# A change to a kernel

A Trainium2 kernel in raw Bass. Each change is traced through the code before it is run; then its result is given, and at the end why.

## The inputs

From the reference program:

~~~python
kernel_name = 'mk_adaln_attn_ffn_d1_seqx_r4_c9ca4f'
~~~

The reference program's inputs, by name, type and shape:

~~~text
x: float32 [4, 512, 512]
fside_BxSxS_0: float32 [4, 512, 512]
cond_512: float32 [4, 128]
L0_cond_w: float32 [512]
L0_cond_u: float32 [512]
L0_attn_ln1_g: float32 [512]
L0_attn_ln1_b: float32 [512]
L0_attn_ln2_g: float32 [512]
L0_attn_ln2_b: float32 [512]
L0_attn_tm_w: float32 [512]
L0_attn_tm_u: float32 [512]
L0_attn_tm_mu_r: float32 [512]
L0_attn_tm_mu_k: float32 [512]
L0_attn_tm_mu_v: float32 [512]
L0_attn_tm_Wr: float32 [512, 512]
L0_attn_tm_Wk: float32 [512, 512]
L0_attn_tm_Wv: float32 [512, 512]
L0_attn_tm_Wout: float32 [512, 512]
L0_attn_cm_mu_r: float32 [512]
L0_attn_cm_mu_k: float32 [512]
L0_attn_cm_Wr: float32 [512, 512]
L0_attn_cm_Wk: float32 [512, 512]
L0_attn_cm_Wv: float32 [512, 512]
L0_cond2_w: float32 [512]
L0_cond2_u: float32 [512]
L0_ffn_gate_w: float32 [32, 512]
L0_ffn_gate_bias: float32 [32]
L0_ffn_fc1_w: float32 [256, 512]
L0_ffn_fc2_w: float32 [512, 256]
L0_ffn_w1: float32 [32, 256, 256]
L0_ffn_w2: float32 [32, 256, 256]
L0_ffn_shared_up_w: float32 [1024, 512]
L0_ffn_shared_down_w: float32 [512, 1024]
~~~

## The kernel

This version passes the check below. Parts that the changes do not touch are left out, as marked.

~~~python
import math
from contextlib import ExitStack
import concourse.bass as bass
from concourse import mybir
F32 = mybir.dt.float32
ALU = mybir.AluOpType
ACT = mybir.ActivationFunctionType
AX = mybir.AxisListType
P = 128
VECTORS = ['cond_w', 'cond2_w', 'cond_u', 'cond2_u', 'tm_u', 'ln1_g', 'ln1_b', 'ln2_g', 'ln2_b',
           'mu_r', 'mu_k', 'mu_v', 'cm_mu_r', 'cm_mu_k']
SQUARES = ['Wr', 'Wk', 'Wv', 'Wout', 'cWr', 'cWk', 'cWv']
# ... lines 13 to 17 left out
class Steps:
    def __init__(self, eng, sem):
        self.eng, self.sem, self.base, self.n = eng, sem, 0, 0
# ... lines 21 to 23 left out
    def wait(self):
        self.eng.wait_ge(self.sem, self.base + self.n)
    def rebase(self, base):
        self.base, self.n = base, 0
def build(nc, A):
    B, C, T = A['xT'].shape
    K = C // P
    E = A['gateT'].shape[1]
    LAT = A['fc1T'].shape[1]
    KL = LAT // P
    INTER = A['w1T'].shape[2]
    KI = INTER // P
# ... lines 36 to 38 left out
    NT = B * TT
    G = 4
    EG = E // G
    TOPG, TOPK = 2, 8
    SLOT_BLOCKS = -(-((B * T * TOPK + E * (P - 1)) // P) // 4) * 4
    assert T == 512 and C == 512 and B == 4 and K == 4
    ROW = LAT + 24
    AT_W, AT_POS, AT_TOKEN = LAT, LAT + TOPK, LAT + 2 * TOPK
    RING = 4
    slots_in = nc.dram_tensor("slots_in", [SLOT_BLOCKS, P, ROW], F32).ap()
    sums = [nc.dram_tensor(f"sums{r}", [B * T + P, LAT], F32).ap() for r in range(RING)]
    xs_dram = nc.dram_tensor("xs_scratch", [B, C, T], F32).ap()
    ctx = ExitStack()
    with ctx:
# ... lines 53 to 56 left out
        def place(*dims):
            n = math.prod(dims)
            at = top[0]
            top[0] += (n + 7) // 8 * 8
            assert top[0] <= limit, (top[0], limit)
            v = arena[:, at:at + n]
            if len(dims) == 1:
                return v
            names = 'abcd'[:len(dims)]
            return v.rearrange(f"p ({' '.join(names)}) -> p {' '.join(names)}",
                               **{c: d for c, d in zip(names, dims)})
# ... lines 68 to 81 left out
        over_rest, floors, log_rest, bonus_b, caps = (place(2, K, B) for _ in range(5))
        ini = place(2, 2)
        MIXES = ['mu_r', 'mu_k', 'mu_v', 'cm_mu_r', 'cm_mu_k']
        mix_columns = place(3, len(MIXES), K)
        MUG, RESTG, FIRSTB = (mix_columns[:, n] for n in range(3))
# ... lines 87 to 125 left out
        ZEROS, ZEROED = 20, 2 * RING
# ... lines 127 to 136 left out
        def dcol_of(table, it):
            return table[:, it['w'], it['k'], bass.ds(it['b'], 1)]
        def column(table, name, k):
            return table[:, MIXES.index(name), k:k + 1]
        def mixed(which):
            return (MIXES[:3], (MR, MK, MV)) if which == 1 else (MIXES[:2:-1], (NK, NR))
        def squares(which, b):
            return MR if which == 1 and b != 1 else NR
        def bank(n):
            return psum[:, n, :]
        S = {n: sem(n) for n in '''
            params_loaded ones_ready cond_summed cond_ready rest_ready log_exp columns_ready
            keys_clipped keys_exp bonus_exp ev_ready euv_ready fwd_done bwd_done den_ready num_ready inv_ready scaled_by_inv fin_done
            gates_ready
            k_loaded0 k_loaded1
            first_x_loaded xa_loaded sigx_ready y_tile
            z1_ready sq1_ready mean1_done var1_done rs1_ready norm1_ready own1_ready mix1_ready
            z2_ready sq2_ready mean2_done var2_done rs2_ready norm2_ready own2_ready mix2_ready mix_columns shifts_ready
            r_mm k_mm v_mm o_mm r2_mm k2_mm v2_mm
            r_evac k_evac v_evac o_evac r2_evac k2_evac k2_ready v2_evac
            x_summed
            xnew_ready xnew_sig xs_ready xs_stored0 xs_stored1
            dve_step act_step sp_settled
            up_loaded down_loaded down_step fg_loaded bias_loaded fg_mm logits_copied rows_copied sig_ready
# ... lines 161 to 167 stand in the diff
        xs_in = [sem(f"xs_in{b}") for b in range(B - 2)]
        y_added = [sem(f"y_added{r}") for r in range(RING)]
        sums_loaded = [[sem(f"sums_loaded{b}_{r}") for r in range(RING)] for b in range(B)]
        def item(i, half, b, k, w, par):
            return dict(i=i, half=half, b=b, k=k, w=w, par=par, prev=None)
        first_items = [item(k, k // 2, 0, k, 0, k % 2) for k in range(K)]
        ORDER = [(1, 0)] + [(0, k) for k in range(K)] + [(1, k) for k in range(1, K)]
        def body_items(b):
            return [item(8 * b + j, 4 * b + j // 2, b - 1 if w else b + 1, k, w, j % 2)
                    for j, (w, k) in enumerate(ORDER)]
        second_items = [item(K + k, (K + k) // 2, 1, k, 0, k % 2) for k in range(K)]
        last_items = [item(8 * (B - 1) + j, 4 * (B - 1) + j // 2, B - 2 + j // K, j % K, 1, j % 2) for j in range(8)]
        def view(dram, b):
            return dram[b].rearrange("(k p) t -> p k t", p=P)
        NB = SLOT_BLOCKS
        NP = NB // 2
        top[0] = kept
        W1 = place(E, KL, INTER)
        top[0] = kept
        XS = place(B, K, T)
        UPW = place(K, SH)
        DOWNW = place(KS, C)
        assert top[0] == kept + E * KL * INTER
        region2 = top[0]
        W2 = place(E, KI, LAT)
# ... lines 193 to 195 left out
        FG = place(K, LAT + E)
        BIAS = place(E)
        SC = place(NT, E)
        assert top[0] <= region2 + K * T
        SB, SEL, EQ, PRE, RM, CW = (place(NT, E) for _ in range(6))
# ... lines 201 to 206 left out
        COL, INC = (place(E, NT) for _ in range(2))
        RM2 = place(E, NT)
        MANY = place(E, NT)
        NBK, ENDB, START = (place(E) for _ in range(3))
        EBL = place(NB, E)
        EQ3 = arena[:, top[0] - NB * E:top[0] - NB * E + NT * TOPK * E]\
            .rearrange("p (n j e) -> p n j e", n=NT, j=TOPK)
# ... lines 214 to 217 left out
        assert top[0] <= end2, (top[0], end2)
        top[0] = kept
        YB = place(B, RING, TT, LAT)
        assert top[0] <= region2
        top[0] = region2
        YL = place(2, KL, T)
        YR = place(NT, LAT)
        assert top[0] <= end2
        top[0] = end2
        HS = place(KS, T)
        hs_end = top[0]
        assert top[0] <= at_keys
        top[0] = at_keys
        XLR = place(NT, ROW)
        rings_end = top[0]
        IDENT = place(P)
        POS = place(NT, TOPK)
        POSU = POS.bitcast(mybir.dt.uint32)
        TOKEN = place(NT)
        SLOT = place(NB)
        EB = place(NB)
        EBU = EB.bitcast(mybir.dt.uint32)
        DEST = place(NB)
        DESTU = DEST.bitcast(mybir.dt.uint32)
        WS = place(NB)
        EQW = place(2, 2, TOPK)
        FC2 = place(KL, C)
        DOWNT = place(2, C)
# ... lines 246 to 253 stand in the diff
        XGB = place(4, 2, ROW)
        assert top[0] <= rings_end
        top[0] = after
        def ld(sp, dst, name):
            return sp.dma_start(dst, A[name].rearrange("(k p) d -> p k d", p=P))
        def pair(dram, i):
            return dram[bass.ds(2 * i, 2)].rearrange("c p d -> p c d")
        def xg_load(sp, i, q, h):
            if not (isinstance(i, int) and i < 4):
                sp.wait_ge(S['t1_mm'], i - 3)
                sp.wait_ge(S['meta_ready'], i - 3)
                sp.sem_inc(S['sp_settled'], 1)
            sp.dma_start(XGB[:, q], pair(slots_in, i)).then_inc(S[f'xg_loaded{q}'], 16)
        def stored(b):
            return 16 * (2 * b + 3)
        def front_done(eng):
            for q in range(2):
                eng.wait_ge(S[f'xs_stored{q}'], stored(B - 3))
            eng.wait_ge(S['xs_ready'], 4 * B)
        def part2_early_sp(sp, bs):
            if 0 in bs:
                sp.wait_ge(S['v_mm'], 4 * B)
                ld(sp, FG[:, :, 0:LAT], 'fc1T').then_inc(S['fg_loaded'], 16)
                ld(sp, FG[:, :, LAT:], 'gateT').then_inc(S['fg_loaded'], 16)
                sp.dma_start(BIAS, A['bias'].partition_broadcast(P)).then_inc(S['bias_loaded'], 16)
# ... lines 279 to 282 left out
        def part2_sp(sp):
# ... lines 284 to 287 left out
            sp.dma_start(DOWNT, down[:, KS - 2:]).then_inc(S['down_loaded'], 16)
            w1 = A['w1T'].rearrange("e (k p) i -> p e k i", p=P)
            w2 = A['w2T'].rearrange("e (k p) i -> p e k i", p=P)
            quarter = E // 4
            sp.wait_ge(S['routed'], 2)
# ... lines 293 to 296 left out
            def load_w1(e, n):
                sp.dma_start(W1[:, e:e + n], w1[:, e:e + n]).then_inc(S['w1_loaded'], 16)
# ... lines 299 to 301 left out
            load_w1(E - 2, 2)
# ... lines 303 to 311 left out
            for k in range(0, KS - 2, 2):
                sp.wait_ge(S['down_step'], (KS - 1) * (B - 1) + k + 2)
                load_w1(E - KS + k, 2)
            sp.wait_ge(S['scattered'], 16 * NT * TOPK)
            for i in range(4):
                xg_load(sp, i, i, 0)
            with sp.Fori(0, NP // 4 - 1) as h:
# ... lines 319 to 323 left out
            for r in range(RING):
                sp.wait_ge(y_added[r], 16 * (NB // RING))
                if r == 0:
                    sp.wait_ge(S['m1_mm'], NP)
                load_sums(0, r)
            for b in range(1, B):
                for r in range(RING):
# ... lines 331 to 336 left out
        def reached(g):
            groups = NT * TOPK // 4
            order = [of for of, _ in stream()]
            first = len(order) // 6
            done = order[:first + (len(order) - first - 2) * g // groups]
            return done.count('up'), done.count('down')
        def part3_pool(pool):
            front_done(pool)
            pool.wait_ge(S['v2_mm'], 4 * B)
            pool.memset(IDENT, 0.0)
            pool.memset(STRICT, 1.0).then_inc(S['ident_ready'], 1)
            pool.wait_ge(S['ident_ready'], 1)
            pool.affine_select(out=IDENT, in_=IDENT, compare_op=ALU.not_equal, fill=1.0, base=0,
                               pattern=[[-1, P]], channel_multiplier=1)
            pool.affine_select(out=STRICT, in_=STRICT, compare_op=ALU.is_gt, fill=0.0, base=0,
                               pattern=[[1, P]], channel_multiplier=-1)
            pool.iota(JCOL, pattern=[[P, NT]], base=0, channel_multiplier=0, allow_small_or_imprecise_dtypes=True)
            pool.iota(TOKEN, pattern=[[P, NT]], base=0, channel_multiplier=1, allow_small_or_imprecise_dtypes=True)
            pool.iota(SLOT, pattern=[[P, NB]], base=1, channel_multiplier=1, allow_small_or_imprecise_dtypes=True)
            pool.iota(ICOL, pattern=[[1, NB]], base=0, channel_multiplier=0,
                      allow_small_or_imprecise_dtypes=True).then_inc(S['ident_ready'], 1)
            pool.wait_ge(S['routed'], 1)
# ... lines 359 to 361 left out
            for n in range(NT):
                if n % TT == 0:
                    pool.wait_ge(S['weighed'], n // TT + 1)
                for j in range(TOPK):
                    if j % 4 == 0:
                        ups, downs = reached((n * TOPK + j) // 4)
# ... lines 368 to 370 left out
                        elif downs:
                            pool.wait_ge(S['down_mm'], K * (downs // KS))
                    pool.indirect_dma_start(rows_in, bass.IndirectOffsetOnAxis(ap=POSU[:, n, j:j + 1], axis=0),
                                            XLR[:, n], None).then_inc(S['scattered'], 16)
            pool.wait_ge(S['scattered'], 16 * TOPK * NT)
            pool.wait_ge(S['sums_zeroed'], 16 * ZEROED)
            for i in range(NP):
                pool.wait_ge(S['y_copied'], i + 1)
                pool.wait_ge(S['meta_ready'], i + 1)
                for c in range(2):
                    g = 2 * i + c
                    if g >= RING:
                        pool.wait_ge(y_added[g % RING], 16 * (g // RING))
                    pool.indirect_dma_start(sums[g % RING], bass.IndirectOffsetOnAxis(ap=DESTU[:, g:g + 1], axis=0),
                                            YO[:, i % 4, c], None, compute_op=ALU.add)\
                        .then_inc(y_added[g % RING], 16)
# ... lines 387 to 397 left out
        def fg_tiles(pe, tiles):
            for n in tiles:
# ... lines 400 to 403 left out
                    pe.wait_ge(*((xs_in[b], 16) if b < B - 2 else (S['xs_ready'], 4 * b + 4)))
                if n == EARLY:
                    pe.wait_ge(S['v2_evac'], 4 * B)
                if 6 <= n < AHEAD:
                    pe.wait_ge(S['rows_copied'], n - 5)
                    pe.wait_ge(S['logits_copied'], n - 5)
                if n == AHEAD:
                    pe.wait_ge(S['r2_evac'], 4 * B)
                if n == NT - 1:
                    pe.wait_ge(S['rows_copied'], AHEAD + 1)
                    pe.wait_ge(S['logits_copied'], AHEAD + 1)
                for k in range(K):
                    ins = pe.matmul(bank(FG_BANK[n])[:, 0:LAT + E], XS[:, b, k, tt * P:(tt + 1) * P], FG[:, k],
                                    start=(k == 0), stop=(k == K - 1))
                ins.then_inc(S['fg_mm'], 1)
        def logits(act, tiles):
            for n in tiles:
                act.wait_ge(S['fg_mm'], n + 1)
                act.activation(SC[:, n], bank(FG_BANK[n])[:, LAT:LAT + E], ACT.Copy).then_inc(S['logits_copied'], 1)
        def rows(dve, tiles):
            for n in tiles:
                dve.wait_ge(S['logits_copied'], n + 1)
                dve.tensor_copy(XLR[:, n, 0:LAT], bank(FG_BANK[n])[:, 0:LAT]).then_inc(S['rows_copied'], 1)
        def part2_pe(pe):
            def product(out, w, x, m, kt):
                for k in range(kt):
                    ins = pe.matmul(out, w[:, k, m * P:(m + 1) * P], x[k], start=(k == 0), stop=(k == kt - 1))
                return ins
            def up(n):
                b, m = divmod(n, KS)
                if n == 0:
                    pe.wait_ge(S['up_loaded'], 16)
                if m == 0 and b < B - 2:
                    pe.wait_ge(xs_in[b], 16)
                if n >= 2:
                    pe.wait_ge(S['up_relu'], n - 1)
                product(bank(n % 2), UPW, [XS[:, b, k] for k in range(K)], m, K).then_inc(S['up_mm'], 1)
            def down(n):
                b, k = divmod(n, KS)
                pe.wait_ge(S['up_ready'], n // 2 + 1)
                if n == 0:
                    pe.wait_ge(S['down_loaded'], 32)
                for m in range(K):
                    if k == 0 and b:
                        pe.wait_ge(S['down_evac'], K * (b - 1) + m + 1)
                    ins = pe.matmul(bank(DOWN_BANK[m]), (DOWNW[:, k] if k < KS - 2 else DOWNT[:, k - KS + 2])[:, m * P:(m + 1) * P], HS[:, k],
                                    start=(k == 0), stop=(k == KS - 1))
                    if k == KS - 1:
                        ins.then_inc(S['down_mm'], 1)
                if k < KS - 1:
                    ins.then_inc(S['down_step'], 1)
            fg_tiles(pe, range(AHEAD, NT))
            def ranks():
                pe.wait_ge(S['selected'], 1)
                pe.wait_ge(S['ident_ready'], 2)
                pe.matmul(bank(5), STRICT, SEL.rearrange("p n e -> p (n e)"), start=True, stop=True)
                pe.matmul(bank(6), ones, SEL.rearrange("p n e -> p (n e)"), start=True, stop=True)\
                  .then_inc(S['ranked'], 1)
            for of, n in stream():
                if of == 'up':
                    up(n)
                else:
                    if n == 0:
                        pe.wait_ge(S['rows_copied'], NT)
                    down(n)
                if of == 'up' and n == 5:
                    ranks()
            def experts(i):
                return [nc.values_load(EBU[0:1, bass.ds(2 * i + c, 1)], engines=(mybir.EngineType.PE,), min_val=0,
                                       max_val=E - 1, skip_runtime_bounds_check_because="the routing caps it")
                        for c in range(2)]
            def t1(i, q, h):
                pe.wait_ge(S[f'xg_loaded{q}'], 16 * h + 16)
                if not (isinstance(i, int) and i < 2):
                    pe.wait_ge(S['xT_copied'], i - 1)
                for c in range(2):
                    for k in range(KL):
                        ins = pe.transpose(bank(q % 2)[:, (c * KL + k) * P:(c * KL + k + 1) * P],
                                           XGB[:, q, c, k * P:(k + 1) * P], IDENT)
# ... lines 483 to 512 stand in the diff
            def four(h, first, last):
                known = {}
                for q in range(4):
                    def at(f, d, *more):
                        f(4 * h + q + d, (q + d) % 4, h + (q + d) // 4, *more)
                    if not (last and q > 2):
                        known[q + 1] = experts(4 * h + q + 1)
                    if q < 2 and not (first and q == 0):
                        known[q - 1] = experts(4 * h + q - 1)
                    if not (last and q > 1):
# ... lines 523 to 529 stand in the diff
            pe.wait_ge(S['up_relu'], KS * B)
            t1(0, 0, 0)
            t1(1, 1, 0)
            pe.wait_ge(S['down_evac'], K * B)
            pe.wait_ge(S['w1_loaded'], 16 * 8)
            pe.wait_ge(S['w2_loaded'], 64)
            m1(0, 0, 0, experts(0))
            four(0, True, False)
            with pe.Fori(1, NP // 4 - 1) as h:
                four(h, False, False)
            four(NP // 4 - 1, False, True)
            m2(NP - 1, 3, NP // 4 - 1, experts(NP - 1))
            def latent(b):
                pe.wait_ge(S['combined'], b + 1)
                if b >= 2:
                    pe.wait_ge(S['yT_ready'], KL * (b - 1))
                for k in range(KL):
                    for tt in range(TT):
                        ins = pe.transpose(bank(3 + 2 * (b % 2) + k)[:, tt * P:(tt + 1) * P],
                                           YR[:, b * TT + tt, k * P:(k + 1) * P], IDENT)
                    ins.then_inc(S['yT_mm'], 1)
            def fc2(b, between):
                pe.wait_ge(S['yT_ready'], KL * (b + 1))
                for m in range(K):
                    if b:
                        pe.wait_ge(S['out_ready'], 4 * (b - 1) + m + 1)
                    product(bank((7, 0, 1, 2)[m]), FC2, [YL[:, b % 2, k] for k in range(KL)], m, KL)\
# ... lines 557 to 559 left out
            pe.wait_ge(S['y_copied'], NP)
            pe.wait_ge(S['fc2_loaded'], 16)
            latent(0)
            for b in range(B):
                fc2(b, lambda: latent(b + 1) if b + 1 < B else None)
        def part2_act(act, step):
            logits(act, range(EARLY, NT))
            front_done(act)
            act.wait_ge(S['logits_copied'], NT)
            act.activation(SC, SC, ACT.Sigmoid).then_inc(S['sig_ready'], 1)
            def shared(b):
                for m in range(KS):
                    n = KS * b + m
                    act.wait_ge(S['up_mm'], n + 1)
                    if b and m < KS - 1:
                        act.wait_ge(S['down_step'], (KS - 1) * (b - 1) + m + 1)
                    elif b:
                        act.wait_ge(S['down_mm'], K * b)
                    act.activation(HS[:, m], bank(n % 2), ACT.Relu).then_inc(S['up_relu'], 1)
                    if m % 2:
                        act.wait_ge(S['up_relu'], n + 1)
                        act.activation(HS[:, m - 1:m + 1], HS[:, m - 1:m + 1], ACT.Square).then_inc(S['up_ready'], 1)
            shared(0)
            shared(1)
            shared(2)
# ... lines 585 to 612 stand in the diff
            four(0, True, False)
            four(1, False, False)
            with act.Fori(2, NP // 4 - 1) as h:
                four(h, False, False)
            four(NP // 4 - 1, False, True)
            result(NP - 1, 3, NP // 4 - 1)
            for b in range(B):
                for k in range(KL):
                    act.wait_ge(S['yT_mm'], KL * b + k + 1)
                    if k == 0 and b >= 2:
                        act.wait_ge(S['fc2_mm'], 4 * (b - 1))
                    act.activation(YL[:, b % 2, k], bank(3 + 2 * (b % 2) + k), ACT.Copy).then_inc(S['yT_ready'], 1)
        def part2_dve(dve, step):
            def did(ins):
                step.did(ins)
                step.wait()
            rows(dve, range(AHEAD, NT))
            front_done(dve)
            dve.memset(XLR[:, :, LAT:ROW], 0.0)
            dve.memset(LOWER, 0.0)
            dve.memset(RM, 1.0)
            dve.memset(MANY, 1.0)
            did(dve.memset(RM2, 1.0))
            for g in range(1, G):
                dve.memset(LOWER[:, g, 0:g], 1.0)
            dve.memset(RM2[:, :, 0], 0.0)
            did(dve.memset(RM[:, :, 0], 0.0))
            dve.wait_ge(S['sig_ready'], 1)
            dve.wait_ge(S['bias_loaded'], 16)
            bias = BIAS.rearrange("p (o e) -> p o e", o=1).to_broadcast([P, NT, E])
# ... lines 643 to 648 left out
            own = GS.rearrange("p n (g o) -> p n g o", o=1).to_broadcast([P, NT, G, G])
            other = GS.rearrange("p n (o g) -> p n o g", o=1).to_broadcast([P, NT, G, G])
            dve.tensor_tensor(RK, other, own, ALU.is_gt)
            did(dve.tensor_tensor(RE, other, own, ALU.is_equal))
            low = LOWER.rearrange("p (o g) h -> p o g h", o=1).to_broadcast([P, NT, G, G])
# ... lines 654 to 658 left out
            spread = lambda v: v.rearrange("p n (g o) -> p (n g) o", o=1).to_broadcast([P, NT * G, EG])
# ... lines 660 to 664 left out
            eighth = T8[:, :, TOPK - 1:TOPK].to_broadcast([P, NT, E])
# ... lines 666 to 670 left out
            did(dve.tensor_scalar(CNT, CNT, -1.0, float(TOPK), ALU.mult, ALU.add))
            over = lambda v: v.rearrange("p (n o) -> p n o", o=1).to_broadcast([P, NT, E])
# ... lines 673 to 680 left out
            did(dve.tensor_scalar(COL, bank(6).rearrange("p (n e) -> p e n", n=NT), float(C), None, ALU.mult))
            did(dve.tensor_tensor_scan(flat(INC), flat(RM2), flat(COL), 0.0, ALU.mult, ALU.add))
            total = INC[:, :, NT - 1:NT].to_broadcast([P, E, NT])
            ramp = JCOL.rearrange("p (o j) -> p o j", o=1).to_broadcast([P, E, NT])
# ... lines 685 to 691 left out
            did(dve.tensor_tensor(INC, INC, START.rearrange("p (e o) -> p e o", o=1).to_broadcast([P, E, NT]), ALU.add))
            did(dve.tensor_tensor(SB, bank(5).rearrange("p (n e) -> p n e", n=NT), INC.rearrange("p e n -> p n e"), ALU.add))
            did(dve.tensor_tensor(SB, SB, SEL, ALU.mult))
            PLACES = XLR[:, :, AT_POS:AT_POS + TOPK]
# ... lines 696 to 698 left out
            dve.tensor_scalar(POSU, PLACES, -1.0, None, ALU.add).then_inc(S['routed'], 1)
            did(dve.tensor_tensor(CW, SEL, SC, ALU.mult))
            did(dve.tensor_reduce(TOT, CW, AX.X, ALU.add))
            did(dve.reciprocal(TOT, TOT))
            did(dve.tensor_scalar(TOT, TOT, ROUTED_SCALE, None, ALU.mult))
            did(dve.tensor_tensor(CW, CW, over(TOT), ALU.mult))
            def weigh(g):
                of = slice(TT * g, TT * (g + 1))
                slot_rows = SB[:, of].rearrange("p n (o e) -> p n o e", o=1).to_broadcast([P, TT, TOPK, E])
                eight = PLACES[:, of].rearrange("p n (j o) -> p n j o", o=1).to_broadcast([P, TT, TOPK, E])
                shares = CW[:, of].rearrange("p n (o e) -> p n o e", o=1).to_broadcast([P, TT, TOPK, E])
                did(dve.tensor_tensor(EQ3[:, of], slot_rows, eight, ALU.is_equal))
                did(dve.tensor_tensor(EQ3[:, of], EQ3[:, of], shares, ALU.mult))
                dve.tensor_reduce(XLR[:, of, AT_W:AT_W + TOPK], EQ3[:, of], AX.X, ALU.add).then_inc(S['weighed'], 1)
            for g in range(B):
                weigh(g)
            ends = ENDB.rearrange("p (o e) -> p o e", o=1).to_broadcast([P, NB, E])
            dve.wait_ge(S['weighed'], NT // TT)
            did(dve.tensor_tensor(EBL, ends, ICOL.rearrange("p (i o) -> p i o", o=1).to_broadcast([P, NB, E]), ALU.is_le))
            did(dve.tensor_reduce(EBF, EBL, AX.X, ALU.add))
            dve.tensor_scalar(EBU, EBF, float(E - 1), None, ALU.min).then_inc(S['routed'], 1)
            down(dve, 0)
            down(dve, 1)
            down(dve, 2)
            down(dve, 3)
            def xT(i, q, h):
                dve.wait_ge(S['t1_mm'], i + 1)
                if not (isinstance(i, int) and i < 2):
                    dve.wait_ge(S['m1_mm'], i - 1)
                dve.tensor_copy(XTB[:, q % 2].rearrange("p c k s -> p (c k s)"), bank(q % 2)).then_inc(S['xT_copied'], 1)
            def meta(i, q):
                mine = bass.ds(2 * i, 2)
                places = SLOT[:, mine].rearrange("p (c o) -> p c o", o=1).to_broadcast([P, 2, TOPK])
                step.did(dve.tensor_tensor(EQW[:, q % 2], XGB[:, q, :, AT_POS:AT_POS + TOPK], places, ALU.is_equal))
                dve.tensor_copy(DESTU[:, mine].rearrange("p (c o) -> p c o", o=1), XGB[:, q, :, AT_TOKEN:AT_TOKEN + 1])
                step.wait()
                step.did(dve.tensor_tensor(EQW[:, q % 2], EQW[:, q % 2], XGB[:, q, :, AT_W:AT_W + TOPK], ALU.mult))
                step.wait()
# ... lines 737 to 747 stand in the diff
                        xT(4 * h + q + 2, (q + 2) % 4, h + (q + 2) // 4)
                        meta(4 * h + q + 2, (q + 2) % 4)
                    if not (last and q > 2):
                        hidden(4 * h + q + 1, (q + 1) % 4, h + (q + 1) // 4)
            xT(0, 0, 0)
            meta(0, 0)
            xT(1, 1, 0)
            meta(1, 1)
            hidden(0, 0, 0)
            four(0, False)
            at, one = step.base + step.n, 2 * 4
            with dve.Fori(1, NP // 4 - 1) as h:
                step.rebase(at + one * (h - 1))
                four(h, False)
                assert step.n == one, step.n
            step.rebase(at + one * (NP // 4 - 2))
            four(NP // 4 - 1, True)
            def combine(b):
                whole = YR[:, b * TT:(b + 1) * TT]
                for r in range(2):
                    dve.wait_ge(sums_loaded[b][r], 16)
                step.did(dve.tensor_tensor(whole, YB[:, b, 0], YB[:, b, 1], ALU.add))
                dve.wait_ge(sums_loaded[b][2], 16)
                step.wait()
                step.did(dve.tensor_tensor(whole, whole, YB[:, b, 2], ALU.add))
                dve.wait_ge(sums_loaded[b][3], 16)
                step.wait()
                dve.tensor_tensor(whole, whole, YB[:, b, 3], ALU.add).then_inc(S['combined'], 1)
            def out(b):
                for m in range(K):
                    dve.wait_ge(S['fc2_mm'], 4 * b + m + 1)
                    dve.tensor_tensor(XN[:, b, m], XN[:, b, m], bank((7, 0, 1, 2)[m]), ALU.add).then_inc(S['out_ready'], 1)
            combine(0)
            combine(1)
            out(0)
            combine(2)
            out(1)
            combine(3)
            out(2)
            out(3)
        def down_tile(dve, b, m):
            n = K * b + m
            dve.wait_ge(S['down_mm'], n + 1)
            dve.tensor_tensor(XN[:, b, m], XN[:, b, m], bank(DOWN_BANK[m]), ALU.add).then_inc(S['down_evac'], 1)
# ... lines 792 to 796 left out
        def _(sp):
# ... lines 798 to 809 left out
            def load_x(b):
# ... lines 811 to 813 left out
                sp.dma_start(XA, view(A['xT'], b)).then_inc(S['xa_loaded'], 16)
# ... lines 815 to 818 left out
            def zero_slots(z):
                per = SLOT_BLOCKS // ZEROS
                sp.dma_start(slots_in[bass.ds(z * per, per)].rearrange("i p d -> p i d"),
                             ZROW.rearrange("p (o d) -> p o d", o=1).to_broadcast([P, per, ROW]))\
                  .then_inc(S['slots_zeroed'], 16)
            def zero_sums(r, half):
                tiles = (slice(0, NT // 2), slice(NT // 2, NT + 1))[half]
                sp.dma_start(sums[r].rearrange("(i p) d -> p i d", p=P)[:, tiles],
                             ZROW[:, 0:LAT].rearrange("p (o d) -> p o d", o=1).to_broadcast([P, tiles.stop - tiles.start, LAT]))\
# ... lines 828 to 830 left out
            def iteration(b, prev, nxt, items, following):
                for n, it in enumerate(items):
# ... lines 833 to 854 left out
            sp.dma_start(XF, view(A['xT'], 0)).then_inc(S['first_x_loaded'], 16)
# ... lines 856 to 870 left out
        def _(pool):
# ... lines 872 to 889 left out
            def slots(items, following, b=None, gates={}, adds=False):
                for n, it in enumerate(items):
# ... lines 892 to 913 left out
            def add_x(b):
                pool.wait_ge(S['z2_ready'], b + 1)
                whole = XN[:, bass.ds(b, 1)].rearrange("p o k t -> p (o k) t")
                pool.dma_start(whole, view(A['xT'], b), accum_op=ALU.add).then_inc(S['x_summed'], 16)
            pool.wait_ge(S['zero_ready'], 1)
            pool.iota(ZROW[:, AT_TOKEN:AT_TOKEN + 1], pattern=[[0, 1]], base=B * T, channel_multiplier=1,
# ... lines 920 to 930 left out
        def _(act):
# ... lines 932 to 936 left out
            step.did(act.activation(wexp, wexp, ACT.Exp, scale=-1.0))
            act.wait_ge(S['cond_summed'], 1)
            act.activation(tf, bank(7)[:, 0:B], ACT.Sigmoid).then_inc(S['cond_ready'], 1)
# ... lines 940 to 944 left out
            def post(it):
# ... lines 946 to 948 left out
                step.did(act.activation(INV, F[:, par, 1], ACT.Ln, scale=dcol_of(rest, it)))
                step.wait()
                act.activation(INV, INV, ACT.Exp, scale=-1.0, bias=dcol_of(log_rest, it)).then_inc(S['inv_ready'], 1)
# ... lines 952 to 955 left out
            def gate_r(b, m):
                act.wait_ge(S['gates_ready'], 4 * b + m)
                act.wait_ge(S['r_mm'], 4 * b + m + 1)
                act.activation(SRt, bank(RKV[m % 2][0]), ACT.Sigmoid).then_inc(S['r_evac'], 1)
            def gate_k(b, m):
                act.wait_ge(S['k_mm'], 4 * b + m + 1)
                act.activation(SKt, bank(RKV[m % 2][1]), ACT.Sigmoid, bias=tmu[:, m:m + 1]).then_inc(S['k_evac'], 1)
# ... lines 963 to 965 left out
            def square(which, b):
                act.wait_ge(S[f'z{which}_ready'], b + 1)
                dst = squares(which, b)
                act.activation(dst, H, ACT.Square).then_inc(S[f'sq{which}_ready'], 1)
            def rsqrt(which, b):
# ... lines 971 to 973 left out
                act.activation(RS, RS, ACT.Exp, scale=-0.5).then_inc(S[f'rs{which}_ready'], 1)
            act.wait_ge(S['mix_columns'], len(MIXES))
            act.wait_ge(S['shifts_ready'], 1)
            def own(which, b, only=None):
                for n, (name, out) in enumerate(zip(*mixed(which))):
# ... lines 979 to 986 left out
                    for k in range(K):
                        if n == 0 and k % 2 == 0:
                            act.wait_ge(S[f'norm{which}_ready'], 2 * b + k // 2 + 1)
                        act.activation(out[:, k], H[:, k], ACT.Identity, scale=column(MUG, name, k),
# ... lines 991 to 1000 left out
            def receptance2(b, m):
                act.wait_ge(S['r2_mm'], 4 * b + m + 1)
                act.activation(R2S[:, m], bank(mix_banks(b)['r2'][m]), ACT.Sigmoid).then_inc(S['r2_evac'], 1)
            def key2(b, m):
                act.wait_ge(S['k2_mm'], 4 * b + m + 1)
                act.activation(K2S[:, m], bank(mix_banks(b)['k2'][m]), ACT.Relu).then_inc(S['k2_evac'], 1)
                if m % 2:
                    act.wait_ge(S['k2_evac'], 4 * b + m + 1)
                    act.activation(K2S[:, m - 1:m + 1], K2S[:, m - 1:m + 1], ACT.Square).then_inc(S['k2_ready'], 1)
            def sig_new(b):
                for m in range(K):
# ... lines 1012 to 1014 left out
                    act.activation(xs_out(b, m), XN[:, bass.ds(b, 1), m].rearrange("p o t -> p (o t)"), ACT.Sigmoid).then_inc(S['xnew_sig'], 1)
# ... lines 1016 to 1071 left out
            act.activation(bonus_b, log_rest, ACT.Exp, scale=-1.0).then_inc(S['log_exp'], 1)
# ... lines 1073 to 1116 left out
        def _(dve):
# ... lines 1118 to 1124 left out
            for n, name in enumerate(MIXES):
# ... lines 1126 to 1156 left out
            step.did(dve.tensor_scalar(caps, scratch32, math.exp(KEY_CAP), None, ALU.mult))
# ... lines 1158 to 1163 left out
            bonus = vec[:, 2:4].rearrange("p w (k o) -> p w k o", o=1).to_broadcast([P, 2, K, B])
            dve.tensor_tensor(bonus_b, bonus, log_rest, ALU.subtract).then_inc(S['columns_ready'], 1)
            def xn(b, m):
                return XN[:, bass.ds(b, 1), m].rearrange("p o t -> p (o t)")
            def xn_all(b):
                return XN[:, bass.ds(b, 1)].rearrange("p o k t -> p (o k) t")
# ... lines 1170 to 1174 left out
            def fwd(it):
# ... lines 1176 to 1179 left out
                d = dcol_of(DECAY, it).to_broadcast([P, T])
# ... lines 1181 to 1186 left out
            def back(it, n):
                par = it['par']
                d = dcol_of(DECAY, it).to_broadcast([P, T])
                return dve.tensor_tensor_scan(F[:, par, n, ::-1], d, F[:, par, n, ::-1],
                                              ini[:, par, n:n + 1], ALU.mult, ALU.add)
            def bonus_den(it):
# ... lines 1193 to 1195 left out
                step.did(dve.scalar_tensor_tensor(F[:, par, 1], EU[:, par], dcol_of(caps, it), F[:, par, 1],
# ... lines 1197 to 1200 left out
            def bonus_num(it):
# ... lines 1202 to 1204 left out
                dve.scalar_tensor_tensor(EUV, EU[:, par], dcol_of(caps, it), KV[:, par], ALU.min, ALU.mult)\
                   .then_inc(S['euv_ready'], 1)
            def fin(it):
                i, k, par = it['i'], it['k'], it['par']
                dve.wait_ge(S['scaled_by_inv'], i + 1)
                last = it['b'] >= B - 2
                if it['w'] and not last and k >= 2:
                    dve.wait_ge(S['k2_mm'], 4 * it['b'] + 4)
                if it['w'] and last:
# ... lines 1214 to 1230 left out
            def product(b, m):
                dve.wait_ge(S['gates_ready'], 4 * b + m + 1)
                dve.wait_ge(S['v_mm'], 4 * b + m + 1)
                dve.tensor_tensor(PROD[:, m], PROD[:, m], bank(RKV[m % 2][2]), ALU.mult).then_inc(S['v_evac'], 1)
            def y_stage(b, ks=range(K)):
                for k in ks:
# ... lines 1237 to 1240 left out
                    ins = dve.scalar_tensor_tensor(xn(b, k), sig, out_scale[:, bass.ds(b, 1)], xn(b, k),
                                                   ALU.mult, ALU.mult)
                    ins.then_inc(S['y_tile'], 1)
            def residual(b, m):
                dve.wait_ge(S['o_mm'], 4 * b + m + 1)
                dve.tensor_tensor(xn(b, m), xn(b, m), bank(O_BANK[m]), ALU.add).then_inc(S['o_evac'], 1)
            def center(which, b):
                dve.wait_ge(S[f'mean{which}_done'], b + 1)
                mean = psum[:, 5:6, :].to_broadcast([P, K, T])
                dve.tensor_tensor(H, xn_all(b), mean, ALU.subtract).then_inc(S[f'z{which}_ready'], 1)
            def normalise(which, b, between=lambda: None):
# ... lines 1252 to 1260 left out
                rs = RS.rearrange("p (o t) -> p o t", o=1).to_broadcast([P, half, T])
# ... lines 1262 to 1264 left out
            def mixes(which, b, between=lambda n: None):
                names, outs = mixed(which)
                for n, (name, out) in enumerate(zip(names, outs)):
# ... lines 1268 to 1271 left out
                    first = FIRSTB[:, MIXES.index(name)].rearrange("p (k o) -> p k o", o=1)
                    ins = dve.tensor_tensor(out[:, :, 0:1], out[:, :, 0:1], first, ALU.add)
                    ins.then_inc(S[f'mix{which}_ready'], 1)
                    between(n)
            def final_a(b, m):
                dve.wait_ge(S['v2_mm'], 4 * b + m + 1)
                dve.wait_ge(S['r2_evac'], 4 * b + m + 1)
                dve.tensor_tensor(R2S[:, m], R2S[:, m], bank(mix_banks(b)['v2'][m]), ALU.mult).then_inc(S['v2_evac'], 1)
# ... lines 1280 to 1283 left out
            def x_side(b, m):
                dve.wait_ge(S['xnew_sig'], 4 * b + m + 1)
                dve.wait_ge(S['fin_done'], side_made(b, m))
                dve.scalar_tensor_tensor(xs_out(b, m), xs_out(b, m), out_scale[:, bass.ds(b, 1)], side(b, m),
# ... lines 1288 to 1294 left out
            def chain(items, following):
                for n, it in enumerate(items):
# ... lines 1297 to 1384 left out
        def _(pe):
# ... lines 1386 to 1391 left out
            pe.matmul(bank(7)[:, 0:B], ones, condT, start=True, stop=True).then_inc(S['cond_summed'], 1)
            pe.wait_ge(S['ones_ready'], 2)
            def xn(b):
                return XN[:, bass.ds(b, 1)].rearrange("p o k t -> p (o k) t")
# ... lines 1396 to 1411 left out
            def rkv(b, m, between={}):
                later = b > 0
                for n, (name, src, done, evac) in enumerate((('Wr', MR, 'r_mm', 'r_evac'), ('Wk', MK, 'k_mm', 'k_evac'),
# ... lines 1415 to 1423 left out
                    product(bank(RKV[m % 2][n]), W[name], src, m, K, S[done])
                    if n in between:
                        between[n]()
            def o_proj(b):
# ... lines 1428 to 1430 left out
                for m in range(K):
# ... lines 1432 to 1436 left out
                    product(bank(O_BANK[m]), W['Wout'], PROD, m, K, S['o_mm'])
            def k2(b):
                last = b == B - 1
# ... lines 1440 to 1443 left out
                for m in range(K):
                    if last and m < 3:
                        pe.wait_ge(S['rows_copied'], AHEAD - 2 + m)
                        pe.wait_ge(S['logits_copied'], AHEAD - 2 + m)
                    if not last:
                        pe.wait_ge(S['k_evac'], 4 * b + (7 if m < 2 else 8))
                    product(bank(mix_banks(b)['k2'][m]), W['cWk'], NK, m, K, S['k2_mm'])
            def r2(b):
                pe.wait_ge(S['mix2_ready'], 2 * b + 2)
                for m in range(K):
# ... lines 1454 to 1457 left out
                    product(bank(mix_banks(b)['r2'][m]), W['cWr'], NR, m, K, S['r2_mm'])
            def v2(b, m):
# ... lines 1460 to 1463 left out
                product(bank(mix_banks(b)['v2'][m]), W['cWv'], K2S, m, K, S['v2_mm'])
# ... lines 1465 to 1483 left out
            turn(bank(0), 4)
            var(1, 0)
            pe.wait_ge(S['rs1_ready'], 1)
            turn(bank(3), 4)
# ... lines 1488 to 1504 left out
def kernel(**inputs):
# ... lines 1506 to 1513 left out
    arrays = {
        'xT': f['x'].transpose(0, 2, 1), 'fT': f['fside_BxSxS_0'].transpose(0, 2, 1), 'condT': f['cond_512'].T,
# ... lines 1516 to 1531 left out
~~~

## The check

Each version is built for the chip and then run in the instruction-level simulator with its race detector on. The run must end, and the outputs must be finite and agree with the reference within bounds. A version can fail by a data race, a semaphore race, a deadlock, NaN or inf, wrong values, a read of memory that it has not written, or a refusal by the build. The simulator fills memory that was never written with NaN and refuses most reads of bytes that still belong to an earlier tile.

## Change 1, to the kernel above

~~~diff
--- before.py
+++ after.py
@@ -161,7 +161,7 @@
             selected ranked routed ident_ready slots_zeroed sums_zeroed zero_ready scattered
             weighed up_mm up_relu up_ready down_mm down_evac w1_loaded w2_loaded
             xg_loaded0 xg_loaded1 xg_loaded2 xg_loaded3 meta_ready
-            t1_mm xT_copied m1_mm h_relu h_ready t2_mm hT_copied m2_mm y_copied
+            t1_mm xT_copied m1_mm h_relu h_ready m2_mm y_copied
             combined yT_mm yT_ready fc2_loaded fc2_mm out_ready out_stored0
             '''.split()}
         w_loaded = {n: sem("loaded_" + n) for n in SQUARES}
@@ -246,8 +246,7 @@
         after = top[0]
         top[0] = end2
         XTB = place(2, 2, KL, P)
-        HB = place(2, 2, INTER)
-        HTB = place(2, 2, KI, P)
+        HTB = place(4, 2, KI, P)
         assert top[0] <= hs_end
         YO = place(4, 2, LAT)
         assert top[0] >= hs_end
@@ -483,30 +482,23 @@
                 ins.then_inc(S['t1_mm'], 1)
             def m1(i, q, h, e):
                 pe.wait_ge(S['xT_copied'], i + 1)
-                if not (isinstance(i, int) and i < 2):
-                    pe.wait_ge(S['h_relu'], i - 1)
+                if not (isinstance(i, int) and i < 4):
+                    pe.wait_ge(S['h_relu'], i - 3)
                 for c in range(2):
-                    for k in range(KL):
-                        ins = pe.matmul(bank(2 + q % 2)[:, c * INTER:(c + 1) * INTER], XTB[:, q % 2, c, k],
-                                        W1[:, bass.ds(e[c], 1), k].rearrange("p o i -> p (o i)"),
-                                        start=(k == 0), stop=(k == KL - 1))
+                    w = W1[:, bass.ds(e[c], 1)].rearrange("p o k i -> p (o k) i")
+                    for m in range(KI):
+                        for k in range(KL):
+                            ins = pe.matmul(bank(2 + q)[:, (c * KI + m) * P:(c * KI + m + 1) * P],
+                                            w[:, k, m * P:(m + 1) * P], XTB[:, q % 2, c, k],
+                                            start=(k == 0), stop=(k == KL - 1))
                 ins.then_inc(S['m1_mm'], 1)
-            def t2(i, q, h):
+            def m2(i, q, h, e):
                 pe.wait_ge(S['h_ready'], i + 1)
-                if not (isinstance(i, int) and i < 2):
-                    pe.wait_ge(S['hT_copied'], i - 1)
-                for c in range(2):
-                    for k in range(KI):
-                        ins = pe.transpose(bank(4 + q % 2)[:, (c * KI + k) * P:(c * KI + k + 1) * P],
-                                           HB[:, q % 2, c, k * P:(k + 1) * P], IDENT)
-                ins.then_inc(S['t2_mm'], 1)
-            def m2(i, q, h, e):
-                pe.wait_ge(S['hT_copied'], i + 1)
                 if not (isinstance(i, int) and i < 2):
                     pe.wait_ge(S['y_copied'], i - 1)
                 for c in range(2):
                     for k in range(KI):
-                        ins = pe.matmul(bank(6 + q % 2)[:, c * LAT:(c + 1) * LAT], HTB[:, q % 2, c, k],
+                        ins = pe.matmul(bank(6 + q % 2)[:, c * LAT:(c + 1) * LAT], HTB[:, q, c, k],
                                         W2[:, bass.ds(e[c], 1), k].rearrange("p o i -> p (o i)"),
                                         start=(k == 0), stop=(k == KI - 1))
                 ins.then_inc(S['m2_mm'], 1)
@@ -523,7 +515,6 @@
                         at(t1, 2)
                     if not (last and q > 2):
                         at(m1, 1, known[q + 1])
-                    at(t2, 0)
                     if not (first and q == 0):
                         at(m2, -1, known[q - 1])
             pe.wait_ge(S['routed'], 2)
@@ -585,28 +576,24 @@
             shared(3)
             def relu(i, q, h):
                 act.wait_ge(S['m1_mm'], i + 1)
-                if not (isinstance(i, int) and i < 2):
-                    act.wait_ge(S['t2_mm'], i - 1)
-                act.activation(HB[:, q % 2].rearrange("p c i -> p (c i)"), bank(2 + q % 2), ACT.Relu)\
+                if not (isinstance(i, int) and i < 4):
+                    act.wait_ge(S['m2_mm'], i - 3)
+                act.activation(HTB[:, q].rearrange("p c k s -> p (c k s)"), bank(2 + q), ACT.Relu)\
                    .then_inc(S['h_relu'], 1)
-            def hT(i, q, h):
-                act.wait_ge(S['t2_mm'], i + 1)
-                if not (isinstance(i, int) and i < 2):
-                    act.wait_ge(S['m2_mm'], i - 1)
-                act.activation(HTB[:, q % 2].rearrange("p c k s -> p (c k s)"), bank(4 + q % 2), ACT.Copy)\
-                   .then_inc(S['hT_copied'], 1)
             def result(i, q, h):
                 act.wait_ge(S['m2_mm'], i + 1)
+                act.wait_ge(S['meta_ready'], i + 1)
                 if not (isinstance(i, int) and i < 4):
                     for c in range(2):
                         act.wait_ge(y_added[(2 * q + c) % RING], 32 * h + 16 * (q // 2) - 16)
-                act.activation(YO[:, q].rearrange("p c d -> p (c d)"), bank(6 + q % 2), ACT.Copy)\
-                   .then_inc(S['y_copied'], 1)
+                for c in range(2):
+                    ins = act.activation(YO[:, q, c], bank(6 + q % 2)[:, c * LAT:(c + 1) * LAT], ACT.Copy,
+                                         scale=WS[:, bass.ds(2 * i + c, 1)])
+                ins.then_inc(S['y_copied'], 1)
             def four(h, first, last):
                 for q in range(4):
                     if not (last and q > 2):
                         relu(4 * h + q + 1, (q + 1) % 4, h + (q + 1) // 4)
-                    hT(4 * h + q, q, h)
                     if not (first and q == 0):
                         result(4 * h + q - 1, (q + 3) % 4, h - (q == 0))
             relu(0, 0, 0)
@@ -737,11 +724,8 @@
                 dve.tensor_reduce(WS[:, mine], EQW[:, q % 2], AX.X, ALU.add).then_inc(S['meta_ready'], 1)
             def hidden(i, q, h):
                 dve.wait_ge(S['h_relu'], i + 1)
-                dve.wait_ge(S['meta_ready'], i + 1)
-                for c in range(2):
-                    ins = dve.scalar_tensor_tensor(HB[:, q % 2, c], HB[:, q % 2, c], WS[:, bass.ds(2 * i + c, 1)],
-                                                   HB[:, q % 2, c], ALU.mult, ALU.mult)
-                ins.then_inc(S['h_ready'], 1)
+                both = HTB[:, q].rearrange("p c k s -> p (c k s)")
+                dve.tensor_tensor(both, both, both, ALU.mult).then_inc(S['h_ready'], 1)
             def four(h, last):
                 for q in range(4):
                     if not (last and q > 1):
~~~

### Trace

1. The hunks, in order.
 - Semaphore list: `t2_mm` and `hT_copied` go.
 - Space: `HB = place(2, 2, INTER)` goes; `HTB` grows from `place(2, 2, KI, P)` to `place(4, 2, KI, P)`.
 - PE: `m1` takes W1 as stationary and XTB as moving operand, writes `bank(2 + q)` (2 to 5), and waits on `h_relu` at i-3. `t2` goes. `m2` waits on `h_ready` and reads `HTB[:, q, c, k]`.
 - PE `four`: `at(t2, 0)` goes.
 - ACT: `relu` writes `HTB[:, q]` and waits on `m2_mm` at i-3. `hT` goes. `result` waits on `meta_ready` and does two Copies with `scale=WS[...]`.
 - DVE: `hidden` squares `HTB[:, q]` in place; its `meta_ready` wait goes.

2. Sizes. `t1` puts 2·KL blocks of 128 columns in one bank, and the old `m1` put 2·INTER columns there. A bank holds 512 fp32, so LAT and INTER are at most 256. With INTER=256 and KI=2, the old HB (2·2·256 = 1024 floats) plus HTB (2·2·2·128 = 1024) come to 2048 floats. The new HTB is 4·2·2·128 = 2048. Since INTER = KI·P, the sums agree for any KI, so the `hs_end` asserts and YO's address do not move.

3. Does `m1` compute the transposed hidden rows? A matmul gives `lhsT.T @ rhs`. `w[:, k, m*P:(m+1)*P]` is [latent 128, inter 128] and `XTB[:, q % 2, c, k]` is [latent 128, slots 128], so the output is [inter block m, slots], summed over k. It lands at column (c·KI+m)·128: offsets 0, 128, 256, 384, which fill the bank. `HTB[:, q]` flattened as `(c k s)` has block (c, k=m) at the same offset, so `relu` copies straight. `m2` takes `HTB[:, q, c, k]` as [inter, slots] against W2 [inter, LAT], giving [slots, LAT]. The layout holds.

4. Four accumulation groups share a bank. The Trainium skill's PSUM page says that the first matmul's flag clears written-bits over the whole bank, and that a second group open at once loses its sum. Here k is the inner loop: each (c, m) group ends before the next starts. The later start clears only bits, not data, and no closed group accumulates again.

5. Weighting. The old form was (h·ws·h) W2, the new one is ws·((h·h) W2). WS is indexed by slot. In the transposed HTB the partition is the inter index, so the scale could not stay there; in `bank(6 + q % 2)` the partition is the slot again, so `WS[:, bass.ds(2 * i + c, 1)]` as a per-partition scale is the right axis. The values agree up to rounding. A zeroed slot gives zero either way.

6. Is the scale operand legal? The ScalarE page says that an ACTIVATE takes scale as an immediate or a per-partition pointer, with SBUF or PSUM operands. `dcol_of(rest, it)` is already a per-partition pointer scale on ACT. Copy needs a closer look: the skill says only that id 128/129 functions get special operand handling, not that they refuse a pointer scale. A plain scaled copy is an operation of this engine, and bias stays immediate. A small risk of refusal remains.

7. The stationary operand now has a runtime offset: `W1[:, bass.ds(e[c], 1)]`, formerly on the moving side. The rearrange `p o k i -> p (o k) i` merges a size-one dim with its neighbour, as `xn_all` does. The slice is one partition dim and 128 contiguous floats. The skill states no restriction that this breaks; `experts` already loads the values for PE. Another small build risk.

8. PSUM reuse. m1(0..3) write banks 2, 3, 4, 5 without an `h_relu` wait. Who used banks 4 and 5 before? `ranks` wrote banks 5 and 6, which DVE reads into SB and COL before its first `routed` increment; PE has `pe.wait_ge(S['routed'], 2)`. Shared-expert output is covered by `pe.wait_ge(S['down_evac'], K * B)`, and the router reads by `rows_copied` at NT, each row copy having waited on its `logits_copied`. m1(0) comes after all of these. m1(4) at q=3 of `four(0, ...)` waits `h_relu` >= 1, so bank 2 was read. m1(41) waits >= 38, i.e. relu(37), also bank 3. Closed.

9. HTB reuse. relu(4) waits `m2_mm` >= 1, so m2(0) has read slot 0; m2(0) itself waited `h_ready` >= 1, so the DVE square on it is over too. relu(41) waits >= 38, i.e. m2(37), the same slot. `hidden(i)` waits `h_relu` >= i+1 and `m2(i)` waits `h_ready` >= i+1. HTB lies over HS: relu(0) needs `m1_mm` >= 1, and m1(0) follows `down_evac` K·B, so every `down` read of HS is finished.

10. The square in place: output and both inputs are the identical range, starting on the same quadrant, so no shifted overlap and no quadrant mismatch arise. `tensor_tensor` has no mode that splits one source over both ports.

11. The dropped DVE wait on `meta_ready`. What else did it order? EQW has two slots: meta(i+2) rewrites what meta(i)'s `tensor_reduce` read. Formerly hidden(i) waited for that reduce before meta(i+2). Now meta(i+1) lies between them, with a `step.wait()` on DVE operations queued after that reduce. The skill calls the VectorE queue strict FIFO, and says that a held start waits for earlier instructions but that DRAIN is no visibility fence. This case is a write after a read, not a read of fresh data. The reduce has been followed by awaited later operations: seeing meta(i+1)'s steps complete covers it if completions on DVE are in order. The kernel relies on just that when it awaits one `did` after several memsets (`LOWER`, then `RM2`) and then rewrites LOWER. This closes the suspicion, with slight residue.

12. WS to ACT: `act.wait_ge(S['meta_ready'], i + 1)` follows the reduce that writes both columns of pair i. Each pair owns its columns, so no rewrite comes. Of the two Copies only the second increments `y_copied`; the ACT queue is FIFO, and the old `hidden` used the same single increment over two operations. m2(i) waits `y_copied` >= i-1 before rewriting bank 6+q%2, so both Copies of i-2 are covered. Pool reads YO after the same count.

13. Deadlock. At trip i PE does t1(i+2), m1(i+1), m2(i-1); ACT does relu(i+1), result(i-1); DVE does xT(i+2), meta(i+2), hidden(i+1). t1(i+2) needs xT(i), of an earlier trip. m1(i+1) needs xT(i+1), earlier, and relu(i-3). m2(i-1) needs hidden(i-1), which is at trip i-2, and result(i-3). relu(i+1) needs m1(i+1), which is ahead of m2 on PE, and m2(i-3). result(i-1) needs m2(i-1) and meta(i-1). xT(i+2) needs t1(i+2) and m1(i). hidden(i+1) needs relu(i+1). No cycle. DVE's `one = 2 * 4` still counts two steps per meta; `hidden` adds none before or after.

14. The tail. `m2(NP - 1, 3, ...)` needs hidden(NP-1), reached at q=2 of the last `four`. `latent(0)` writes banks 3 and 4 only after `y_copied` >= NP; the ACT queue runs every relu before the last result, so the relu reads of banks 2 to 5 are over. latent(1) on banks 5 and 6 and fc2 on 7, 0, 1, 2 follow that too. YB over W1 is still held by `m1_mm` >= NP, which now also covers the stationary reads.

15. Weighing: no certain fault was found. The riskiest new access is `relu` writing `HTB[:, q]` over a slot that PE may still read, closed by `act.wait_ge(S['m2_mm'], i - 3)`. The remaining doubts are the builder's view of a runtime stationary operand and Copy with a pointer scale, and the EQW rewrite. The forecast is a pass.

Verdict before the run: it passes the check (chance of passing: 87 in 100).

### Result

The version was refused by the build.

~~~text
AssertionError: a register-held lhsT / LDWEIGHTS address is not supported with float32 operands
  line 1368, in build: @block.tensor
  line 1488, in _: part2_pe(pe)
  line 527, in part2_pe: m1(0, 0, 0, experts(0))
  line 491, in m1: ins = pe.matmul(bank(2 + q)[:, (c * KI + m) * P:(c * KI + m + 1) * P],
~~~

## Trying a fix

Step 7 of the trace met this operand and rated it a small build risk. The refused `lhsT` in `m1` is `w`, cut at `bass.ds(e[c], 1)`: a PE register, F32 data. The transposed product needs W1 stationary, so with float32 operands a repair must supply the chosen weights at a fixed address.

~~~diff
--- before.py
+++ after.py
@@ -162,5 +162,5 @@
             weighed up_mm up_relu up_ready down_mm down_evac w1_loaded w2_loaded
             xg_loaded0 xg_loaded1 xg_loaded2 xg_loaded3 meta_ready
-            t1_mm xT_copied m1_mm h_relu h_ready m2_mm y_copied
+            t1_mm xT_copied w1_ready m1_mm h_relu h_ready m2_mm y_copied
             combined yT_mm yT_ready fc2_loaded fc2_mm out_ready out_stored0
             '''.split()}
@@ -247,5 +247,6 @@
         top[0] = end2
         XTB = place(2, 2, KL, P)
-        HTB = place(4, 2, KI, P)
+        W1S = place(2, KL, INTER)
+        HTB = place(2, 2, KI, P)
         assert top[0] <= hs_end
         YO = place(4, 2, LAT)
@@ -483,12 +484,12 @@
             def m1(i, q, h, e):
                 pe.wait_ge(S['xT_copied'], i + 1)
+                pe.wait_ge(S['w1_ready'], i + 1)
                 if not (isinstance(i, int) and i < 4):
                     pe.wait_ge(S['h_relu'], i - 3)
                 for c in range(2):
-                    w = W1[:, bass.ds(e[c], 1)].rearrange("p o k i -> p (o k) i")
                     for m in range(KI):
                         for k in range(KL):
                             ins = pe.matmul(bank(2 + q)[:, (c * KI + m) * P:(c * KI + m + 1) * P],
-                                            w[:, k, m * P:(m + 1) * P], XTB[:, q % 2, c, k],
+                                            W1S[:, c, k, m * P:(m + 1) * P], XTB[:, q % 2, c, k],
                                             start=(k == 0), stop=(k == KL - 1))
                 ins.then_inc(S['m1_mm'], 1)
@@ -499,5 +500,5 @@
                 for c in range(2):
                     for k in range(KI):
-                        ins = pe.matmul(bank(6 + q % 2)[:, c * LAT:(c + 1) * LAT], HTB[:, q, c, k],
+                        ins = pe.matmul(bank(6 + q % 2)[:, c * LAT:(c + 1) * LAT], HTB[:, q % 2, c, k],
                                         W2[:, bass.ds(e[c], 1), k].rearrange("p o i -> p (o i)"),
                                         start=(k == 0), stop=(k == KI - 1))
@@ -575,9 +576,17 @@
             shared(2)
             shared(3)
+            act.wait_ge(S['routed'], 2)
+            act.wait_ge(S['down_mm'], K * B)
+            act.wait_ge(S['w1_loaded'], 16 * 8)
             def relu(i, q, h):
+                for c in range(2):
+                    e = nc.values_load(EBU[0:1, bass.ds(2 * i + c, 1)], engines=(mybir.EngineType.Activation,), min_val=0,
+                                       max_val=E - 1, skip_runtime_bounds_check_because="the routing caps it")
+                    ins = act.activation(W1S[:, c], W1[:, bass.ds(e, 1)].rearrange("p o k i -> p (o k) i"), ACT.Copy)
+                ins.then_inc(S['w1_ready'], 1)
                 act.wait_ge(S['m1_mm'], i + 1)
-                if not (isinstance(i, int) and i < 4):
-                    act.wait_ge(S['m2_mm'], i - 3)
-                act.activation(HTB[:, q].rearrange("p c k s -> p (c k s)"), bank(2 + q), ACT.Relu)\
+                if not (isinstance(i, int) and i < 2):
+                    act.wait_ge(S['m2_mm'], i - 1)
+                act.activation(HTB[:, q % 2].rearrange("p c k s -> p (c k s)"), bank(2 + q), ACT.Relu)\
                    .then_inc(S['h_relu'], 1)
             def result(i, q, h):
@@ -725,5 +734,5 @@
             def hidden(i, q, h):
                 dve.wait_ge(S['h_relu'], i + 1)
-                both = HTB[:, q].rearrange("p c k s -> p (c k s)")
+                both = HTB[:, q % 2].rearrange("p c k s -> p (c k s)")
                 dve.tensor_tensor(both, both, both, ALU.mult).then_inc(S['h_ready'], 1)
             def four(h, last):
~~~

Every `m1` operand is now at a fixed address, and the hidden rows still arrive transposed without `t2`. `W1S` takes half of HTB's space, so the total stays at 2048 floats with KL and KI of 2. relu(i) stages pair i only after relu(i-1) has awaited m1(i-1). The `down_mm` wait protects HS. The new risks are the register load on ACT and, hidden until now, Copy with a pointer scale or the EQW rewrite. Chance of passing: 77 in 100.

The patched version passed the check.

The run confirms that a fixed `W1S` operand gets past the refusal, and that the scaled Copy and the EQW rewrite pass this check; the patched version was not run on a chip. The patch cures the fault and keeps the transposes out. It gives up two of the four HTB slots, and its one staging buffer keeps the copy for a pair from overlapping the `m1` before it. DOWNT, 1024 floats, could hold a second buffer after the last `down`.

## Why change 1 failed

The rule comes from the message: the builder does not support a float32 lhsT whose address sits in a register. Before the change the same register offset stood on the moving side, with `XTB[:, q % 2, c, k]` stationary at a fixed address. `m2` still does so with W2, and the passing version leaves that as it was.

On a chip. The build refuses this version, so no program exists and nothing reaches a chip.

The trace in hindsight. Step 7 went wrong. It isolated the right operand, "The stationary operand now has a runtime offset", and noted that it was "formerly on the moving side". It then let the suspicion go as "Another small build risk", taking the lack of a known restriction for permission.

The printed code pointed the other way. Every other visible matmul or transpose has a fixed stationary address, and `m2` and the old `m1` both keep the register-indexed weights on the moving side. That made this a first use of its kind, in float32, deserving far more doubt than step 15 gave it.

Step 4 also misplaced a loss, without effect on its conclusion. When a second group starts in a bank × quadrant where a first is still open, the second start clears the first group's bits, so it is the first group that loses its partial sum.

The refused build tested neither step 6's Copy with a pointer scale nor step 11's argument about the EQW rewrite. The patched version keeps both as the change wrote them, and it passed with the race detector on.

To carry over. When a change swaps matmul operands, check whether the new stationary operand is addressed through a register: this builder refuses a register-held lhsT in float32, though it accepts the same offset on the moving side.
